# A change to a kernel

A Trainium2 kernel in Tile for eight cores. Each change is traced through the code before it is run; then its result is given, and at the end why.

## The inputs

From the reference program:

~~~python
kernel_name = 'mk_conv_seq_d1_conv_nchw512_r2_c1aab3'
_drawn_inputs = setup_float32
def setup_float32(seed: int=0):
    np.random.seed(seed)
    _w = jnp.asarray
    def _rec_inputs():
        import jax
        import jax.numpy as jnp
        _gk = jax.random.key(0)
        x = 7.22e-05 + 1 * jax.random.normal(jax.random.fold_in(_gk, 1), (4, 256, 32, 32), jnp.float32)
        return x
    x = _rec_inputs()
    def _L0_conv_setup():
        import jax, jax.numpy as jnp
        import numpy as np
        C = 256
        CQK = C // 8
        key = jax.random.key(0)
        ks = jax.random.split(key, 7)
        s = 0.02
        x = jax.random.normal(ks[0], (4, C, 32, 32), dtype=jnp.float32)
        Wq = jax.random.normal(ks[1], (CQK, C), dtype=jnp.float32) * s
        bq = jnp.zeros((CQK,), dtype=jnp.float32)
        Wk = jax.random.normal(ks[2], (CQK, C), dtype=jnp.float32) * s
        bk = jnp.zeros((CQK,), dtype=jnp.float32)
        Wv = jax.random.normal(ks[3], (C, C), dtype=jnp.float32) * s
        bv = jnp.zeros((C,), dtype=jnp.float32)
        return {'x': x, 'Wq': Wq, 'bq': bq, 'Wk': Wk, 'bk': bk, 'Wv': Wv, 'bv': bv}
    _L0_conv_all = _L0_conv_setup()
    _L0_conv_in = {k: v for k, v in _L0_conv_all.items() if k in ('Wq', 'bq', 'Wk', 'bk', 'Wv', 'bv')}
    del _L0_conv_all
    return {'x': x, 'L0_conv_Wq': _L0_conv_in['Wq'], 'L0_conv_bq': _L0_conv_in['bq'], 'L0_conv_Wk': _L0_conv_in['Wk'], 'L0_conv_bk': _L0_conv_in['bk'], 'L0_conv_Wv': _L0_conv_in['Wv'], 'L0_conv_bv': _L0_conv_in['bv']}
def setup_float32(seed=0):
    import zlib
    import numpy as np
    out = dict(_drawn_inputs(seed))
    spreads = {'L0_conv_bq': (0.0, 0.8), 'L0_conv_bk': (0.0, 0.8), 'L0_conv_bv': (0.0, 0.1)}
    factors = {'L0_conv_Wq': 4.268, 'L0_conv_Wk': 4.042, 'L0_conv_Wv': 3.241}
    for name, (base, spread) in spreads.items():
        noise = np.random.default_rng([zlib.crc32(name.encode()), seed]).standard_normal(out[name].shape)
        drawn = base * np.exp(spread * noise) if base else spread * noise
        out[name] = jnp.asarray(drawn.astype(out[name].dtype))
    for name, factor in factors.items():
        out[name] = (out[name] * factor).astype(out[name].dtype)
    return out
def setup_inputs():
    return {k: jnp.asarray(v).astype(jnp.bfloat16) for k, v in setup_float32(0).items()}
~~~

## The kernel

This version passes the check below.

~~~python
import concourse.bass as bass
from concourse import mybir
from concourse.libnrt import (
    PhysicalAddress,
    get_dma_mask_from_physical,
    logical_to_physical_core_id,
)
from concourse.masks import make_identity
P = 128
BF = mybir.dt.bfloat16
F32 = mybir.dt.float32
ACT = mybir.ActivationFunctionType
ALU = mybir.AluOpType
AX = mybir.AxisListType
ENG = mybir.EngineType
NT = 4
VW = 130
def input_shard_spec():
    return {
        "x": (("core_b", "core_a"), None, None, None),
        "L0_conv_Wv": ("hbm", None),
    }
def kernel(tc, ins, outs):
    nc = tc.nc
    x = ins["x"].rearrange("b (k p) h w -> p (b k) (h w)", p=P)
    out = outs[0].rearrange("b (k p) h w -> p (b k) (h w)", p=P).rearrange(
        "p a (t j) -> p a t j", t=NT
    )
    wq, wk, wv = ins["L0_conv_Wq"], ins["L0_conv_Wk"], ins["L0_conv_Wv"]
    bq, bk, bv = ins["L0_conv_bq"], ins["L0_conv_bk"], ins["L0_conv_bv"]
    def place(arm):
        rank = arm.logical % 8
        base = arm.logical - rank
        phys = [
            logical_to_physical_core_id(base + r, arm.node_id_4, trn_type="TRN2")
            for r in range(8)
        ]
        return rank, phys
    def batch(rank):
        core_a, core_b = rank // 4, rank // 2 % 2
        return core_b * 2 + core_a
    with (
        tc.sbuf_pool(name="sb", bufs=1) as sb,
        tc.sbuf_pool(name="wk", bufs=2) as wkp,
        tc.psum_pool(name="ps", bufs=1) as psp,
    ):
        x_sb = sb.tile([P, 2, 1024], BF, name="x_sb")
        wq_sb = sb.tile([32, 256], BF, name="wq_sb")
        wk_sb = sb.tile([32, 256], BF, name="wk_sb")
        wv_sb = sb.tile([P, 256], BF, name="wv_sb")
        bq_sb = sb.tile([P, 1], BF, name="bq_sb")
        bk_sb = sb.tile([P, 1], BF, name="bk_sb")
        bv_sb = sb.tile([P, 2], BF, name="bv_sb")
        bv32 = sb.tile([P, 2], F32, name="bv32")
        xb = sb.tile([P, 2, NT, P], F32, name="xb")
        full = [sb.tile([P, 4, 2, 2, P], BF, name=f"full{i}") for i in range(NT)]
        ident = sb.tile([P, P], BF, name="ident")
        warm = sb.tile([P, 512], BF, name="warm")
        negid = sb.tile([P, P], BF, name="negid")
        wkT = sb.tile([P, 2, P], BF, name="wkT")
        wqT = sb.tile([P, 2, P], BF, name="wqT")
        wvT = sb.tile([P, 2, P], BF, name="wvT")
        vT = sb.tile([P, 2, 8, VW], BF, name="vT")
        ka = sb.tile([P, 1024], BF, name="ka")
        qd = sb.tile([P, NT, P], BF, name="qd")
        junk = sb.tile([P, 512], BF, name="junk")
        with tc.collective(
            replica_groups=[list(range(8))],
            shared_outs=[vT[:], *(t[:] for t in full)],
            sems=NT * 2 + 1,
        ) as cc:
            vsem = cc.sems[NT * 2]
            with tc.manual_schedule(
                engines={ENG.PE, ENG.Activation, ENG.DVE, ENG.SP, ENG.Pool}
            ):
                nc.sync.dma_start(out=wk_sb[:], in_=wk[:, :])
                nc.scalar.dma_start(out=x_sb[:, :, 0:512], in_=x[:, :, 0:512])
                nc.sync.dma_start(out=wq_sb[:], in_=wq[:, :])
                nc.scalar.dma_start(out=x_sb[:, :, 512:1024], in_=x[:, :, 512:1024])
                nc.sync.dma_start(out=wv_sb[:], in_=wv[:, :])
                nc.sync.dma_start(out=bk_sb[96:128, :], in_=bk[:].unsqueeze(1))
                nc.sync.dma_start(out=bq_sb[96:128, :], in_=bq[:].unsqueeze(1))
                nc.vector.memset(warm[:], 0.0)
                nc.vector.memset(qd[0:96], 0.0)
                hp = nc.tensor.partition_id() % 2
                tab = wkp.tile([P, 1], F32, name="tab")
                nc.scalar.activation(tab[:], warm[:, 0:1], ACT.Exp)
                make_identity(nc, ident[:])
                nc.gpsimd.memset(ka[0:96], -1.0)
                nc.gpsimd.tensor_scalar(negid[:], ident[:], -1.0, None, op0=ALU.mult)
                nc.gpsimd.dma_start(out=bv_sb[:], in_=bv[:].rearrange("(k p) -> p k", p=P))
                hg = nc.gpsimd.partition_id() % 2
                nc.gpsimd.memset(vT[:, 0, :, P:VW], 1.0)
                nc.gpsimd.tensor_copy(bv32[:], bv_sb[:])
                x_t = x_sb[:].rearrange("p k (t h i) -> p k t h i", t=NT, h=2)
                def residual(f, ch):
                    k = hg if ch == 0 else 1 - hg
                    nc.gpsimd.tensor_scalar(
                        xb[:, ch, 2 * f : 2 * f + 2, :],
                        x_t[:, bass.ds(k, 1), 2 * f : 2 * f + 2, bass.ds(hg, 1), :],
                        bv32[:, bass.ds(k, 1)],
                        None,
                        op0=ALU.add,
                    )
                def bank(i, shape, name, dt=F32):
                    return psp.tile(shape, dt, name=name, offset=2048 * i)
                pwm = bank(4, [P, 512], "pwm")
                def warm_up(cols):
                    nc.tensor.matmul(
                        pwm[:, 0:cols], warm[:, 0:P], warm[:, 0:cols], start=True, stop=True
                    )
                warm_up(512)
                pw = {}
                def w_trans(w, b, src):
                    pw[w] = bank(b, [P, 2, 32], f"pw{w}", BF)
                    for kc in range(2):
                        nc.tensor.transpose(
                            pw[w][:, kc, :], src[:, kc * P : (kc + 1) * P], ident[0:32, 0:32]
                        )
                def w_evac(copy, w, dst):
                    copy(
                        dst[:].rearrange("p k (g d) -> p k g d", g=4),
                        pw[w][:].unsqueeze(2).to_broadcast([P, 2, 4, 32]),
                    )
                pk = {}
                pq = {}
                def k_mm(i, b, lo, n):
                    pk[i] = bank(b, [P, n], f"pk{i}")
                    for kc in range(2):
                        nc.tensor.matmul(
                            pk[i][:],
                            wkT[:, kc, :],
                            x_sb[:, kc, lo : lo + n],
                            start=kc == 0,
                            stop=kc == 1,
                        )
                def q_mm(it, b, n):
                    pq[it] = bank(b, [P, n, P], f"pq{it}")
                    for kc in range(2):
                        nc.tensor.matmul(
                            pq[it][:],
                            wqT[:, kc, :],
                            x_t[:, kc, it : it + n, bass.ds(hp, 1), :],
                            start=kc == 0,
                            stop=kc == 1,
                        )
                def add_bias(eng, dst, src, b):
                    if eng is nc.vector:
                        nc.vector.tensor_scalar(dst, src, b[96:128, :], None, op0=ALU.add)
                    else:
                        nc.scalar.activation(dst, src, ACT.Identity, bias=b[96:128, :])
                def k_evac(eng, i, lo, n):
                    add_bias(eng, ka[96:128, lo : lo + n], pk[i][96:128], bk_sb)
                def q_evac(eng, it, n):
                    add_bias(eng, qd[96:128, it : it + n, :], pq[it][96:128], bq_sb)
                def s1_half(it, h):
                    if isinstance(s1[it], list):
                        return s1[it][h][:]
                    return s1[it][:, h * 512 : (h + 1) * 512]
                def s1_mm(it, h):
                    nc.tensor.matmul(
                        s1_half(it, h),
                        qd[:, it, :],
                        ka[:, h * 512 : (h + 1) * 512],
                        start=True,
                        stop=True,
                    )
                def v_proj(c):
                    pv = bank((7, 3)[c], [P, 4, P], f"pv{c}")
                    for j in range(4):
                        jt = c * 4 + j
                        for kc in range(2):
                            nc.tensor.matmul(
                                pv[:, j, :],
                                x_sb[:, kc, jt * P : (jt + 1) * P],
                                wvT[:, kc, :],
                                start=kc == 0,
                                stop=kc == 1,
                            )
                    return pv
                def v_evac(c, pv):
                    nc.scalar.copy(vT[:, 0, c * 4 : (c + 1) * 4, 0:P], pv[:])
                row_max, nm = {}, {}
                s1, s2, e, acc, rec = {}, {}, {}, {}, {}
                def max_part(it, h):
                    src = s1_half(it, h)
                    if h == 0:
                        row_max[it] = wkp.tile([P, 1], F32, name="mh")
                        nm[it] = wkp.tile([P, 1], F32 if it else BF, name="mf" if it else "m")
                        nc.vector.reduce_max(row_max[it][:], src, axis=AX.X)
                    else:
                        nc.vector.tensor_scalar(
                            junk[:],
                            src,
                            row_max[it][:],
                            None,
                            op0=ALU.max,
                            op1=ALU.max,
                            accum_out=nm[it][:],
                        )
                def full_max(it):
                    nm[it] = wkp.tile([P, 1], F32, name="mf")
                    nc.vector.reduce_max(nm[it][:], s1[it][:], axis=AX.X)
                def make_diag(eng, it):
                    for lo, hi in ((0, 96), (96, 128)):
                        eng.tensor_scalar(
                            qd[0 : hi - lo, it, lo:hi],
                            ident[lo:hi, lo:hi],
                            nm[it][lo:hi, :],
                            None,
                            op0=ALU.mult,
                        )
                def sT_mm(it, b, halves=(0, 1)):
                    if 0 in halves:
                        s2[it] = [bank(b + h, [P, 4, P], f"s2_{it}_{h}") for h in range(2)]
                    for h in halves:
                        for j in range(4):
                            jt = h * 4 + j
                            nc.tensor.matmul(
                                s2[it][h][:, j, :],
                                ka[:, jt * P : (jt + 1) * P],
                                qd[:, it, :],
                                start=it > 0 or j == 0,
                                stop=it > 0,
                            )
                def sub_max(it, h):
                    nc.tensor.matmul(
                        s2[it][h][:],
                        nm[it][:, 0:1].to_broadcast([P, P]),
                        negid[:].unsqueeze(1).to_broadcast([P, 4, P]),
                        start=False,
                        stop=True,
                    )
                def exp(it, h):
                    if h == 0:
                        e[it] = wkp.tile([P, 8, P], BF, name="e")
                    nc.scalar.activation(e[it][:, h * 4 : (h + 1) * 4, :], s2[it][h][:], ACT.Exp)
                def av(it, ch, lo, hi):
                    if lo == 0 and ch == 0:
                        acc[it] = [
                            bank((0, 6, 0, 2)[it] + c, [P, 512], f"acc{it}_{c}") for c in range(2)
                        ]
                    n = P + 1 - ch
                    for jt in range(lo, hi):
                        nc.tensor.matmul(
                            acc[it][ch][:, 0:n],
                            e[it][:, jt, :],
                            vT[:, ch, jt, 0:n],
                            start=jt == 0,
                            stop=jt == 7,
                        )
                def recip(it):
                    rec[it] = wkp.tile([P, 1], F32, name="r")
                    nc.vector.reciprocal(rec[it][:], acc[it][0][:, P : P + 1])
                o = {}
                def scale(it, ch):
                    o[it, ch] = wkp.tile([P, P], BF, name=f"o{ch}")
                    nc.scalar.activation(
                        o[it, ch][:], acc[it][ch][:, 0:P], ACT.Copy, scale=rec[it][:]
                    )
                def pT(it, ch):
                    return acc[it][ch][:, 256:320].bitcast(BF)
                def out_t(it, ch):
                    nc.tensor.transpose(pT(it, ch), o[it, ch][:], ident[:])
                def finish(it, ch):
                    nc.vector.tensor_tensor(
                        full[it][:, 0, ch, 0, :], pT(it, ch), xb[:, ch, it, :], op=ALU.add
                    )
                def scale_v(it, ch):
                    o[it, ch] = wkp.tile([P, P], BF, name=f"o{ch}")
                    nc.vector.tensor_scalar(
                        o[it, ch][:], acc[it][ch][:, 0:P], rec[it][:], None, op0=ALU.mult
                    )
                w_trans("k", 5, wk_sb)
                w_evac(nc.vector.tensor_copy, "k", wkT)
                warm_up(512)
                warm_up(512)
                w_trans("q", 6, wq_sb)
                w_evac(nc.scalar.copy, "q", wqT)
                k_mm(0, 0, 0, 256)
                k_evac(nc.scalar, 0, 0, 256)
                k_mm(1, 1, 256, 256)
                k_evac(nc.scalar, 1, 256, 256)
                q_mm(0, 5, 1)
                q_evac(nc.vector, 0, 1)
                k_mm(2, 2, 512, 256)
                k_evac(nc.scalar, 2, 512, 256)
                pwv = bank(7, [P, 2, P], "pwv", BF)
                for kc in range(2):
                    nc.tensor.transpose(
                        pwv[:, kc, :], wv_sb[:, kc * P : (kc + 1) * P], ident[:]
                    )
                nc.vector.tensor_copy(wvT[:], pwv[:])
                k_mm(3, 3, 768, 256)
                k_evac(nc.scalar, 3, 768, 256)
                s1[0] = [bank(4 + h, [P, 512], f"s1_0_{h}") for h in range(2)]
                s1_mm(0, 0)
                max_part(0, 0)
                q_mm(1, 6, 1)
                q_evac(nc.scalar, 1, 1)
                pv0 = v_proj(0)
                v_evac(0, pv0)
                s1_mm(0, 1)
                max_part(0, 1)
                pv1 = v_proj(1)
                v_evac(1, pv1)
                q_mm(2, 2, 2)
                q_evac(nc.scalar, 2, 2)
                s1[1] = bank(0, [P, 1024], "s1_1")
                s1_mm(1, 0)
                s1_mm(1, 1)
                residual(0, 0)
                residual(0, 1)
                residual(1, 0)
                for arm in tc.SwitchCoreId([ENG.Pool], n=256):
                    rank, phys = place(arm)
                    peer = rank ^ 1
                    pa = PhysicalAddress.from_phys(phys[peer])
                    mask = get_dma_mask_from_physical(phys[rank], phys[peer])
                    cc.remote_dma(
                        vT[:, 1].rearrange("p j c -> p (j c)"),
                        vT[:, 0].rearrange("p j c -> p (j c)"),
                        remote_sem=vsem,
                        pid=pa.pnc,
                        routing_id=pa.rid,
                        dma_engine_mask=mask,
                    )
                    cc.wait_inc(vsem, bin(mask).count("1"), acquire=[vT[:, 1]])
                for h in range(2):
                    sT_mm(0, 6, (h,))
                    sub_max(0, h)
                    exp(0, h)
                s1[2] = bank(2, [P, 1024], "s1_2")
                s1_mm(2, 0)
                s1_mm(2, 1)
                full_max(1)
                make_diag(nc.gpsimd, 1)
                residual(1, 1)
                av(0, 0, 0, 4)
                s1[3] = [bank(4 + h, [P, 512], f"s1_3_{h}") for h in range(2)]
                s1_mm(3, 0)
                full_max(2)
                av(0, 0, 4, 8)
                recip(0)
                make_diag(nc.vector, 2)
                av(0, 1, 0, 8)
                scale(0, 0)
                scale(0, 1)
                max_part(3, 0)
                sT_mm(1, 6)
                exp(1, 0)
                exp(1, 1)
                s1_mm(3, 1)
                out_t(0, 0)
                finish(0, 0)
                out_t(0, 1)
                finish(0, 1)
                max_part(3, 1)
                sT_mm(2, 2)
                exp(2, 0)
                exp(2, 1)
                av(1, 0, 0, 8)
                recip(1)
                make_diag(nc.vector, 3)
                av(1, 1, 0, 8)
                scale(1, 0)
                scale(1, 1)
                av(2, 0, 0, 4)
                sT_mm(3, 4, (0,))
                exp(3, 0)
                out_t(1, 0)
                finish(1, 0)
                sT_mm(3, 4, (1,))
                exp(3, 1)
                out_t(1, 1)
                finish(1, 1)
                av(2, 0, 4, 8)
                recip(2)
                scale_v(2, 0)
                av(2, 1, 0, 8)
                scale_v(2, 1)
                out_t(2, 0)
                finish(2, 0)
                av(3, 0, 0, 4)
                out_t(2, 1)
                finish(2, 1)
                av(3, 1, 0, 4)
                av(3, 0, 4, 8)
                recip(3)
                scale_v(3, 0)
                av(3, 1, 4, 8)
                scale(3, 1)
                out_t(3, 0)
                finish(3, 0)
                out_t(3, 1)
                finish(3, 1)
            for arm in tc.SwitchCoreId([ENG.Pool, ENG.SP], n=256):
                rank, phys = place(arm)
                masks = [get_dma_mask_from_physical(phys[r], phys[0]) for r in range(1, 8)]
                if rank == 0:
                    for it in range(NT):
                        for g in range(2):
                            src = full[it][:, 2 * g : 2 * g + 2]
                            n_in = sum(
                                2 * bin(masks[r - 1]).count("1")
                                for r in range(1, 8)
                                if batch(r) // 2 == g
                            )
                            cc.wait_inc(cc.sems[it * 2 + g], n_in, acquire=[src])
                            nc.sync.dma_start(
                                out=out[:, 4 * g : 4 * g + 4, it],
                                in_=src.rearrange("p b k h i -> p (b k) (h i)"),
                            )
                else:
                    pa = PhysicalAddress.from_phys(phys[0])
                    b, h = batch(rank), rank % 2
                    for it in range(NT):
                        for ch in range(2):
                            cc.remote_dma(
                                full[it][:, b, ch ^ h, h, :],
                                full[it][:, 0, ch, 0, :],
                                remote_sem=cc.sems[it * 2 + b // 2],
                                pid=pa.pnc,
                                routing_id=pa.rid,
                                dma_engine_mask=masks[rank - 1],
                            )
~~~

## The check

Each version is built for the chip and then run in the instruction-level simulator with its race detector on. The run must end, and the outputs must be finite and agree with the reference within bounds. A version can fail by a data race, a semaphore race, a deadlock, NaN or inf, wrong values, a read of memory that it has not written, or a refusal by the build. The simulator fills memory that was never written with NaN and refuses most reads of bytes that still belong to an earlier tile. Tile gives a tile its slot at its first write; tiles of one tag take their slots in the order in which the code first writes them, while other ready work may be reordered; a deadlock over slots is found when the kernel is built.

## Change 1, to the kernel above

~~~diff
--- before.py
+++ after.py
@@ -61,6 +61,8 @@
         wqT = sb.tile([P, 2, P], BF, name="wqT")
         wvT = sb.tile([P, 2, P], BF, name="wvT")
         vT = sb.tile([P, 2, 8, VW], BF, name="vT")
+        kk = sb.tile([P, 1024], BF, name="kk")
+        qq = sb.tile([P, NT, P], BF, name="qq")
         ka = sb.tile([P, 1024], BF, name="ka")
         qd = sb.tile([P, NT, P], BF, name="qd")
         junk = sb.tile([P, 512], BF, name="junk")
@@ -73,23 +75,27 @@
             with tc.manual_schedule(
                 engines={ENG.PE, ENG.Activation, ENG.DVE, ENG.SP, ENG.Pool}
             ):
+                def four(b):
+                    return b[:].unsqueeze(0).to_broadcast([4, 32])
                 nc.sync.dma_start(out=wk_sb[:], in_=wk[:, :])
-                nc.scalar.dma_start(out=x_sb[:, :, 0:512], in_=x[:, :, 0:512])
-                nc.sync.dma_start(out=wq_sb[:], in_=wq[:, :])
-                nc.scalar.dma_start(out=x_sb[:, :, 512:1024], in_=x[:, :, 512:1024])
-                nc.sync.dma_start(out=wv_sb[:], in_=wv[:, :])
-                nc.sync.dma_start(out=bk_sb[96:128, :], in_=bk[:].unsqueeze(1))
-                nc.sync.dma_start(out=bq_sb[96:128, :], in_=bq[:].unsqueeze(1))
+                nc.scalar.dma_start(out=x_sb[:, :, 0:256], in_=x[:, :, 0:256])
+                nc.sync.dma_start(out=x_sb[:, :, 256:512], in_=x[:, :, 256:512])
+                nc.scalar.dma_start(out=wq_sb[:], in_=wq[:, :])
+                nc.sync.dma_start(out=x_sb[:, :, 512:768], in_=x[:, :, 512:768])
+                nc.scalar.dma_start(out=wv_sb[:], in_=wv[:, :])
+                nc.sync.dma_start(out=x_sb[:, :, 768:1024], in_=x[:, :, 768:1024])
                 nc.vector.memset(warm[:], 0.0)
                 nc.vector.memset(qd[0:96], 0.0)
                 hp = nc.tensor.partition_id() % 2
                 tab = wkp.tile([P, 1], F32, name="tab")
                 nc.scalar.activation(tab[:], warm[:, 0:1], ACT.Exp)
+                nc.gpsimd.dma_start(out=bk_sb[:], in_=four(bk))
                 make_identity(nc, ident[:])
-                nc.gpsimd.memset(ka[0:96], -1.0)
-                nc.gpsimd.tensor_scalar(negid[:], ident[:], -1.0, None, op0=ALU.mult)
+                nc.gpsimd.dma_start(out=bq_sb[:], in_=four(bq))
+                nc.gpsimd.tensor_scalar(negid[:], ident[:], -0.25, None, op0=ALU.mult)
                 nc.gpsimd.dma_start(out=bv_sb[:], in_=bv[:].rearrange("(k p) -> p k", p=P))
                 hg = nc.gpsimd.partition_id() % 2
+                nc.gpsimd.memset(ka[0:96], -1.0)
                 nc.gpsimd.memset(vT[:, 0, :, P:VW], 1.0)
                 nc.gpsimd.tensor_copy(bv32[:], bv_sb[:])
                 x_t = x_sb[:].rearrange("p k (t h i) -> p k t h i", t=NT, h=2)
@@ -110,6 +116,7 @@
                         pwm[:, 0:cols], warm[:, 0:P], warm[:, 0:cols], start=True, stop=True
                     )
                 warm_up(512)
+                warm_up(256)
                 pw = {}
                 def w_trans(w, b, src):
                     pw[w] = bank(b, [P, 2, 32], f"pw{w}", BF)
@@ -146,40 +153,41 @@
                         )
                 def add_bias(eng, dst, src, b):
                     if eng is nc.vector:
-                        nc.vector.tensor_scalar(dst, src, b[96:128, :], None, op0=ALU.add)
+                        nc.vector.tensor_scalar(dst, src, b[:], None, op0=ALU.add)
                     else:
-                        nc.scalar.activation(dst, src, ACT.Identity, bias=b[96:128, :])
+                        nc.scalar.activation(dst, src, ACT.Identity, bias=b[:])
                 def k_evac(eng, i, lo, n):
-                    add_bias(eng, ka[96:128, lo : lo + n], pk[i][96:128], bk_sb)
+                    add_bias(eng, kk[:, lo : lo + n], pk[i][:], bk_sb)
                 def q_evac(eng, it, n):
-                    add_bias(eng, qd[96:128, it : it + n, :], pq[it][96:128], bq_sb)
+                    add_bias(eng, qq[:, it : it + n, :], pq[it][:], bq_sb)
                 def s1_half(it, h):
                     if isinstance(s1[it], list):
                         return s1[it][h][:]
                     return s1[it][:, h * 512 : (h + 1) * 512]
-                def s1_mm(it, h):
+                def s1_mm(it, h, rows=slice(0, P)):
                     nc.tensor.matmul(
                         s1_half(it, h),
-                        qd[:, it, :],
-                        ka[:, h * 512 : (h + 1) * 512],
+                        qq[rows, it, :],
+                        kk[rows, h * 512 : (h + 1) * 512],
                         start=True,
                         stop=True,
                     )
-                def v_proj(c):
-                    pv = bank((7, 3)[c], [P, 4, P], f"pv{c}")
-                    for j in range(4):
+                pv = {}
+                def v_proj(c, lo=0, hi=4):
+                    if lo == 0:
+                        pv[c] = bank((2, 3)[c], [P, 4, P], f"pv{c}")
+                    for j in range(lo, hi):
                         jt = c * 4 + j
                         for kc in range(2):
                             nc.tensor.matmul(
-                                pv[:, j, :],
+                                pv[c][:, j, :],
                                 x_sb[:, kc, jt * P : (jt + 1) * P],
                                 wvT[:, kc, :],
                                 start=kc == 0,
                                 stop=kc == 1,
                             )
-                    return pv
-                def v_evac(c, pv):
-                    nc.scalar.copy(vT[:, 0, c * 4 : (c + 1) * 4, 0:P], pv[:])
+                def v_evac(c):
+                    nc.scalar.copy(vT[:, 0, c * 4 : (c + 1) * 4, 0:P], pv[c][:])
                 row_max, nm = {}, {}
                 s1, s2, e, acc, rec = {}, {}, {}, {}, {}
                 def max_part(it, h):
@@ -211,7 +219,7 @@
                             op0=ALU.mult,
                         )
                 def sT_mm(it, b, halves=(0, 1)):
-                    if 0 in halves:
+                    if it not in s2:
                         s2[it] = [bank(b + h, [P, 4, P], f"s2_{it}_{h}") for h in range(2)]
                     for h in halves:
                         for j in range(4):
@@ -220,8 +228,25 @@
                                 s2[it][h][:, j, :],
                                 ka[:, jt * P : (jt + 1) * P],
                                 qd[:, it, :],
-                                start=it > 0 or j == 0,
-                                stop=it > 0,
+                                start=True,
+                                stop=True,
+                            )
+                def group(g):
+                    return slice(32 * g, 32 * g + 32)
+                def s1_and_sT():
+                    s1[1] = bank(0, [P, 1024], "s1_1")
+                    s2[0] = [bank(6 + h, [P, 4, P], f"s2_0_{h}") for h in range(2)]
+                    for h in range(2):
+                        s1_mm(1, h, group(h))
+                    for j in range(4):
+                        for h in range(2):
+                            jt = h * 4 + j
+                            nc.tensor.matmul(
+                                s2[0][h][:, j, :],
+                                kk[group(2 + h), jt * P : (jt + 1) * P],
+                                qq[group(2 + h), 0, :],
+                                start=j == 0,
+                                stop=False,
                             )
                 def sub_max(it, h):
                     nc.tensor.matmul(
@@ -236,7 +261,7 @@
                         e[it] = wkp.tile([P, 8, P], BF, name="e")
                     nc.scalar.activation(e[it][:, h * 4 : (h + 1) * 4, :], s2[it][h][:], ACT.Exp)
                 def av(it, ch, lo, hi):
-                    if lo == 0 and ch == 0:
+                    if it not in acc:
                         acc[it] = [
                             bank((0, 6, 0, 2)[it] + c, [P, 512], f"acc{it}_{c}") for c in range(2)
                         ]
@@ -274,44 +299,51 @@
                 w_trans("k", 5, wk_sb)
                 w_evac(nc.vector.tensor_copy, "k", wkT)
                 warm_up(512)
-                warm_up(512)
-                w_trans("q", 6, wq_sb)
-                w_evac(nc.scalar.copy, "q", wqT)
                 k_mm(0, 0, 0, 256)
                 k_evac(nc.scalar, 0, 0, 256)
+                w_trans("q", 6, wq_sb)
+                w_evac(nc.vector.tensor_copy, "q", wqT)
                 k_mm(1, 1, 256, 256)
                 k_evac(nc.scalar, 1, 256, 256)
                 q_mm(0, 5, 1)
                 q_evac(nc.vector, 0, 1)
                 k_mm(2, 2, 512, 256)
                 k_evac(nc.scalar, 2, 512, 256)
+                k_mm(3, 3, 768, 256)
+                k_evac(nc.scalar, 3, 768, 256)
                 pwv = bank(7, [P, 2, P], "pwv", BF)
                 for kc in range(2):
                     nc.tensor.transpose(
                         pwv[:, kc, :], wv_sb[:, kc * P : (kc + 1) * P], ident[:]
                     )
                 nc.vector.tensor_copy(wvT[:], pwv[:])
-                k_mm(3, 3, 768, 256)
-                k_evac(nc.scalar, 3, 768, 256)
                 s1[0] = [bank(4 + h, [P, 512], f"s1_0_{h}") for h in range(2)]
                 s1_mm(0, 0)
                 max_part(0, 0)
                 q_mm(1, 6, 1)
                 q_evac(nc.scalar, 1, 1)
-                pv0 = v_proj(0)
-                v_evac(0, pv0)
+                v_proj(0, 0, 2)
                 s1_mm(0, 1)
                 max_part(0, 1)
-                pv1 = v_proj(1)
-                v_evac(1, pv1)
+                v_proj(0, 2, 4)
+                v_evac(0)
+                s1_and_sT()
                 q_mm(2, 2, 2)
                 q_evac(nc.scalar, 2, 2)
-                s1[1] = bank(0, [P, 1024], "s1_1")
-                s1_mm(1, 0)
-                s1_mm(1, 1)
+                v_proj(1)
+                v_evac(1)
+                for h in range(2):
+                    sub_max(0, h)
+                    exp(0, h)
+                s1[2] = [bank(2 + h, [P, 512], f"s1_2_{h}") for h in range(2)]
+                s1[3] = [bank(4 + h, [P, 512], f"s1_3_{h}") for h in range(2)]
+                for g, (it, h) in enumerate(((2, 0), (2, 1), (3, 0), (3, 1))):
+                    s1_mm(it, h, group(g))
+                for f in range(2):
+                    nc.gpsimd.tensor_copy(
+                        ka[96:128, f * 512 : (f + 1) * 512], kk[96:128, f * 512 : (f + 1) * 512]
+                    )
                 residual(0, 0)
-                residual(0, 1)
-                residual(1, 0)
                 for arm in tc.SwitchCoreId([ENG.Pool], n=256):
                     rank, phys = place(arm)
                     peer = rank ^ 1
@@ -326,74 +358,72 @@
                         dma_engine_mask=mask,
                     )
                     cc.wait_inc(vsem, bin(mask).count("1"), acquire=[vT[:, 1]])
-                for h in range(2):
-                    sT_mm(0, 6, (h,))
-                    sub_max(0, h)
-                    exp(0, h)
-                s1[2] = bank(2, [P, 1024], "s1_2")
-                s1_mm(2, 0)
-                s1_mm(2, 1)
+                nc.gpsimd.tensor_copy(qd[96:128, 1:NT, :], qq[96:128, 1:NT, :])
+                residual(0, 1)
                 full_max(1)
-                make_diag(nc.gpsimd, 1)
-                residual(1, 1)
+                make_diag(nc.vector, 1)
+                sT_mm(1, 6, (0,))
+                max_part(2, 0)
                 av(0, 0, 0, 4)
-                s1[3] = [bank(4 + h, [P, 512], f"s1_3_{h}") for h in range(2)]
-                s1_mm(3, 0)
-                full_max(2)
+                exp(1, 0)
+                sT_mm(1, 6, (1,))
+                max_part(2, 1)
                 av(0, 0, 4, 8)
+                max_part(3, 0)
+                exp(1, 1)
+                av(1, 0, 0, 4)
+                av(0, 1, 0, 8)
+                av(1, 0, 4, 8)
+                make_diag(nc.gpsimd, 2)
                 recip(0)
-                make_diag(nc.vector, 2)
-                av(0, 1, 0, 8)
+                av(1, 1, 0, 4)
+                max_part(3, 1)
                 scale(0, 0)
                 scale(0, 1)
-                max_part(3, 0)
-                sT_mm(1, 6)
-                exp(1, 0)
-                exp(1, 1)
-                s1_mm(3, 1)
+                sT_mm(2, 2, (0,))
+                recip(1)
+                scale(1, 0)
+                out_t(0, 1)
+                make_diag(nc.vector, 3)
                 out_t(0, 0)
+                finish(0, 1)
+                av(1, 1, 4, 8)
+                sT_mm(2, 2, (1,))
+                exp(2, 0)
+                out_t(1, 0)
+                sT_mm(3, 4, (0,))
                 finish(0, 0)
-                out_t(0, 1)
-                finish(0, 1)
-                max_part(3, 1)
-                sT_mm(2, 2)
-                exp(2, 0)
                 exp(2, 1)
-                av(1, 0, 0, 8)
-                recip(1)
-                make_diag(nc.vector, 3)
-                av(1, 1, 0, 8)
-                scale(1, 0)
-                scale(1, 1)
+                scale_v(1, 1)
+                exp(3, 0)
                 av(2, 0, 0, 4)
-                sT_mm(3, 4, (0,))
-                exp(3, 0)
-                out_t(1, 0)
+                out_t(1, 1)
+                sT_mm(3, 4, (1,))
+                av(2, 0, 4, 8)
                 finish(1, 0)
-                sT_mm(3, 4, (1,))
+                av(2, 1, 0, 4)
+                finish(1, 1)
+                recip(2)
+                av(2, 1, 4, 8)
+                av(3, 0, 0, 4)
+                scale_v(2, 0)
                 exp(3, 1)
-                out_t(1, 1)
-                finish(1, 1)
-                av(2, 0, 4, 8)
-                recip(2)
-                scale_v(2, 0)
-                av(2, 1, 0, 8)
-                scale_v(2, 1)
+                scale(2, 1)
                 out_t(2, 0)
                 finish(2, 0)
-                av(3, 0, 0, 4)
+                av(3, 0, 4, 8)
                 out_t(2, 1)
+                recip(3)
+                av(3, 1, 0, 8)
+                scale(3, 0)
+                out_t(3, 0)
+                scale(3, 1)
+                out_t(3, 1)
                 finish(2, 1)
-                av(3, 1, 0, 4)
-                av(3, 0, 4, 8)
-                recip(3)
-                scale_v(3, 0)
-                av(3, 1, 4, 8)
-                scale(3, 1)
-                out_t(3, 0)
                 finish(3, 0)
-                out_t(3, 1)
                 finish(3, 1)
+                residual(1, 0)
+                residual(1, 1)
             for arm in tc.SwitchCoreId([ENG.Pool, ENG.SP], n=256):
                 rank, phys = place(arm)
                 masks = [get_dma_mask_from_physical(phys[r], phys[0]) for r in range(1, 8)]
~~~

### Trace

1. The diff, hunk by hunk.
 - New SBUF tiles `kk` [128,1024] and `qq` [128,4,128], 3 KiB per partition.
 - Loads: x in four 256-column pieces over SP and ACT; `wq` and `wv` move to ACT; `bk_sb`/`bq_sb` are filled on all 128 partitions from Pool through `four(b)`; `negid` becomes -0.25; the memset of `ka[0:96]` moves later.
 - `warm_up(256)` is added on bank 4, and one `warm_up(512)` goes.
 - Bias adds write `kk` and `qq` on 128 partitions instead of `ka`/`qd` rows 96..127.
 - `s1_mm` takes `rows` and reads `qq`/`kk`. `v_proj` can be split, with pv0 moving from bank 7 to bank 2.
 - `sT_mm` always sets start and stop; `s1_and_sT` uses banks 0, 1, 6, 7.
 - `s2` and `acc` are created on the first call.
 - The order is rewritten; Pool copies `kk` to `ka` and `qq` to `qd`; `make_diag` changes engines; `residual(1, 0)` and `residual(1, 1)` move to the end.

2. Bias tiles. `wkT` and `wqT` hold the 32 rows four times (`p k (g d)`, g=4), so partition 32g+d needs bias d. `four(b)` is [4,32] in order g, d, hence 128 elements for [128,1]. The order agrees; an SWDGE source may repeat. The printed lines do not show how the builder treats the two shapes, so nothing rests on that.

3. Does the fourfold copy spoil the scores? `s1_mm(0,h)` keeps all 128 rows and so gives 4qk, and `nm[0]` is 4·max. `sub_max(0,h)` multiplies by `negid`, -0.25, and subtracts max. The `s2[0]` matmuls use `group(2+h)`, 32 rows, hence qk once. For it=1..3 each `s1_mm` uses one group, giving qk. The diagonal path uses `ka[0:96] = -1.0` with the row maximum. The scales agree.

4. Who writes `ka[96:128]` and `qd[96:128]`? The Pool loop copies `kk[96:128]` in two 512-column halves, and `qd[96:128, 1:NT, :]` comes from `qq` before `sT_mm(1, 6, (0,))`. Tile 0 no longer reads `qd`. Rows 0..95 of `qd` come from the memset and `make_diag`: columns 0..95 on their own rows, columns 96..127 on rows 0..31. Each column then sums to -nm. Both tiles are written before their reads.

5. Row groups in parallel: can two collide in one bank? The Trainium skill's PSUM page says different row tiles must not write one bank at the same time. In `s1_and_sT`, groups 0, 1, 2, 3 go to banks 0, 1, 6, 7. The later loop sends groups 0..3 to banks 2, 3, 4, 5. For j=0, 1, ..., 3 each bank of `s2[0]` keeps its one group. The following `sub_max` uses all rows of the array on banks 6 and 7, as the next accumulation of the same group. No two of these row groups share a bank.

6. Accumulation bits in `s2[0]`: j=0 starts and clears the bank, j=1..3 find clear bits and overwrite, `sub_max` adds. Nothing else writes banks 6 and 7 between, since `q_mm(2, 2, 2)` and `v_proj(1)` use banks 2 and 3. For it>0 each `sT_mm` column block is one matmul with start. Sound.

7. Bank reuse.
 - Bank 2: pk2, pv0, pq2, s1_2 follow one another, with each evacuation written before the next first write.
 - Banks 6/7: s2_0 is read by `exp(0,h)` before `sT_mm(1, 6, ...)`; acc1 begins after `exp(1, 1)`.
 - Banks 0/1: s1_1 is read by `full_max(1)` before `av(0,...)`; `finish(0, 0)` stands before `av(2, 0, 0, 4)`, and `finish(0, 1)` before `av(2, 1, 0, 4)`.
 - Banks 2/3: s2_2 is consumed by `exp(2, 1)` before `av(3, 0, 0, 4)`. Banks 4/5: `max_part(3, 1)` precedes `sT_mm(3, 4, (0,))`.
 No overlap is found.

8. Tags with two slots. `e`: the third is written by `exp(2, 0)` after `av(0, 1, 0, 8)`, the fourth by `exp(3, 0)` after `av(1, 1, 4, 8)`. `mf`: nm[1], nm[2], nm[3]; nm[3] is first written in `max_part(3, 1)`, after `make_diag(nc.vector, 1)`. `o0` third, `scale_v(2, 0)`, comes after `out_t(0, 0)`; fourth, `scale(3, 0)`, after `out_t(1, 0)`. `o1` and `r` go likewise. No slot cycle.

9. Does Pool's `wait_inc` on `vsem` block a partner? The send precedes it and depends on `vT[:, 0]`, filled by `v_evac` and the memset. Those need nothing from the peer. `make_diag(nc.gpsimd, 2)` comes later. No cycle.

10. The moved residuals: who writes `xb` before each `finish`? `residual(f, ch)` writes `xb[:, ch, 2f:2f+2, :]`. `residual(0, 0)` and `residual(0, 1)` cover it=0,1 for both ch, ahead of `finish(0, 0)`; those four reads are served. it=2,3 are written only by `residual(1, 0)` and `residual(1, 1)`.

11. Both old calls are removed, and the new ones stand after `finish(3, 1)`. Run the last trips: `finish(2, 0)` reads `xb[:, 0, 2, :]`, 512 bytes per partition, with only slices 0 and 1 of `xb` written. `finish(2, 1)` reads `xb[:, 1, 2, :]`; `finish(3, 0)` and `finish(3, 1)` read slice 3. All four are earlier accesses than the residual writes, so the dependency that Tile records is write-after-read: the Pool write waits for the DVE read.

12. Could another write fill those bytes? `xb` is a single tile of `sb` with bufs=1; no memset, DMA or other instruction names it. The semaphores order the residual after the read, so no schedule lets it come first, and no race arises either. The read meets bytes never written, filled with NaN.

13. Weighing. The row groups, bank reuse and copied operands close. The fault of step 11 is certain on every schedule: DVE's `finish(2, 0)` reads unwritten `xb`. The forecast is an uninitialised read.

Verdict before the run: it reads memory that it has not written, or goes out of bounds (chance of passing: 3 in 100).

### Result

The version read memory that it had not written, or went out of bounds.

~~~text
concourse.bass_interp.WorkerFailure: Worker process crashed during simulation: 1 (exit code 1), 2 (exit code 1), 3 (exit code 1), 4 (exit code 1), 5 (exit code 1), 6 (exit code 1), 7 (exit code 1), 8 (exit code 1)
Worker 1 raised RuntimeError: Attempt to read data for sbuf tensor xb_111 (id: 14) accessed memory that's uninitialized
(The other workers' errors are in this exception's `raised`, and on stderr.)
~~~

## Trying a fix

Steps 10 to 13 found this fault: the message's uninitialized `xb_111` is `xb`, whose slices 2 and 3 `finish(2, 0)` reads first. All eight workers fail. Both writers must precede that read; after `make_diag(nc.gpsimd, 2)` they still follow the Pool work that feeds the matmuls.

~~~diff
--- before.py
+++ after.py
@@ -376,4 +376,6 @@
                 av(1, 0, 4, 8)
                 make_diag(nc.gpsimd, 2)
+                residual(1, 0)
+                residual(1, 1)
                 recip(0)
                 av(1, 1, 0, 4)
@@ -423,6 +425,4 @@
                 finish(3, 0)
                 finish(3, 1)
-                residual(1, 0)
-                residual(1, 1)
             for arm in tc.SwitchCoreId([ENG.Pool, ENG.SP], n=256):
                 rank, phys = place(arm)
~~~

`residual(1, 0)` and `residual(1, 1)` now write slices 2 and 3 before all four late `finish` calls, so Tile records a read after a write. They need only `x_sb` and `bv32`, hence no cycle, and no tile or count changes. The remaining risk is a fault that the crash hid: a race in the reordered tail or wrong values from the fourfold scores. The recount of banks and slots finds none. Chance of passing: 88 in 100.

The patched version passed the check.

The run confirms that the patched version passes; it was not run on a chip. The two hunks were tested only together. The patch cures the fault, giving up only the place of the two residual calls after `finish(3, 1)`. The cause's "slices 2 and 3 `finish(2, 0)` reads first" is too wide: that call reads slice 2, and slice 3 is first read by `finish(3, 0)`. "Both writers must precede that read" is too strict: `finish(2, 0)` reads `xb[:, 0, 2, :]`, which only `residual(1, 0)` writes, while `residual(1, 1)` must precede `finish(2, 1)`.

## Why change 1 failed

Dependencies follow the order in which the code traces accesses, so a producer traced after its reader waits for that reader and cannot feed it. The rule that memory must be written before it is read comes from the check and its message; the order comes from the code. In the original kernel both calls stood ahead of the late reads.

By the code a chip would be harmed too: DVE would add whatever SBUF held, so half the output tiles would be wrong; not run.

The trace in hindsight. The forecast was right. Steps 10 to 12 decided it, and they hold.

Step 9 starts from a wrong premise: "Does Pool's `wait_inc` on `vsem` block a partner?" treats it as a wait on Pool. By default it executes nothing; here later accesses of `vT[:, 1]` wait for the count. That there is no cycle stands.

Step 11's 512 bytes is right: 128 fp32 values. Step 7's bank order and step 8's slot order recount correctly.

Step 2 left open how the builder treats `four(b)`. The failing run got past the build, and the patched version keeps that line and passes, which settles the doubt. No second fault showed.

To carry over. When a change reorders helper calls in a hand-ordered Tile kernel, list for each moved producer the exact slices it writes and check that every reader meant to take its values is still traced after it; a producer traced later waits for the reader instead of feeding it.
